# A change to a kernel

A Trainium2 kernel in raw Bass. Each change is traced through the code before it is run; then its result is given, and at the end why.

## The inputs

From the reference program:

~~~python
kernel_name = 'mk_vit_tower_d1_tok_img768_r4_48a25b'
~~~

The reference program's inputs, by name, type and shape:

~~~text
x: float32 [64, 3, 96, 96]
L0_tok_conv_w: float32 [192, 3, 16, 16]
L0_tok_conv_b: float32 [192]
L0_tok_pos_table: float32 [1024, 192]
L0_attn_Wq: float32 [192, 192]
L0_attn_Wk: float32 [192, 192]
L0_attn_bk: float32 [192]
L0_attn_Wv: float32 [192, 192]
L0_attn_bv: float32 [192]
L0_attn_gq: float32 [192]
L0_attn_gk: float32 [192]
L0_attn_Wo: float32 [192, 192]
L0_attn_bo: float32 [192]
L0_ffn_Ws: float32 [192, 9]
L0_ffn_bs: float32 [9]
L0_ffn_W1: float32 [9, 192, 768]
L0_ffn_b1: float32 [9, 768]
L0_ffn_W2: float32 [9, 768, 192]
L0_ffn_b2: float32 [9, 192]
~~~

## The kernel

This version passes the check below. Parts that the changes do not touch are left out, as marked.

~~~python
from contextlib import ExitStack
import concourse.bass as bass
from concourse import mybir
F32 = mybir.dt.float32
I32 = mybir.dt.int32
ALU = mybir.AluOpType
ACT = mybir.ActivationFunctionType
AX = mybir.AxisListType
P = 128
IMAGES, CHANNELS, SIDE = 64, 3, 96
PATCH = 16
GRID = SIDE // PATCH
SEQ = GRID * GRID
TOKENS = IMAGES * SEQ
TILES = TOKENS // P
D = 192
DB = D - P
PIXELS = CHANNELS * PATCH * PATCH
KC = PIXELS // P
HEADS, HD = 12, 16
HEADS_A = P // HD
PAIRS = HEADS // 2
DFF = 768
FC = DFF // P
# ... lines 25 to 36 stand in the diff
K2 = 2 * SEQ
TE = TILES * EXPERTS
POS_TABLE_SIDE = 32
CONSTS = {}
_at = 0
for _name, _n in (("ident", P), ("before", P), ("ones", P), ("first", EXPERTS), ("thresholds", TILES),
# ... lines 43 to 47 left out
def tile_at(i, k):
    return 2 * i + k, k % 2, i + k // 2
def vit_kernel(nc, patches, conv_w, conv_b, pos, w_qkv, w_o, gq, gk, w_router, w1, w1_rest, w2, b2, consts, ids, out):
    packed = nc.dram_tensor("packed_tokens", (GROUPS * P, ROW), F32, kind="Internal").ap()
    v_dram = nc.dram_tensor("v_rows", (TOKENS, D), F32, kind="Internal").ap()
    v_by_image = v_dram.rearrange("(n k) d -> k n d", k=SEQ)
    with ExitStack() as ctx:
        def sb(name, cols, dt=F32):
            return ctx.enter_context(nc.sbuf_tensor(name, [P, cols], dt))
        def sem(name):
            return ctx.enter_context(nc.semaphore(name))
        bank = [ctx.enter_context(nc.psum_tensor(f"bank{i}", [P, 512], F32)) for i in range(8)]
        W1A = sb("W1A", EXPERTS * DFF)
        W1B = sb("W1B", EXPERTS * DFF)
        W2 = sb("W2", EXPERTS * FC * D)
        B2 = sb("B2", EXPERTS * D)
        H = sb("H", TILES * D)
# ... lines 65 to 69 left out
        LOG = sb("LOG", TE)
        KEEP1 = sb("KEEP1", TILES)
# ... lines 72 to 76 left out
        GROUP_EXPERT = sb("GROUP_EXPERT", GROUPS, I32)
        def const(name, rows=P):
# ... lines 79 to 88 left out
        CW = cut(KC * D)
        WQKV = [cut(3 * D) for _ in range(2)]
# ... lines 91 to 96 left out
        XF = [cut(ROW) for _ in range(2)]
        YR = [cut(D) for _ in range(2)]
        OR = [cut(2 * P) for _ in range(2)]
        BASE = [cut(D) for _ in range(4)]
# ... lines 101 to 105 left out
        KR = ring(0, nk)
        SB = ring(2 * nk, ns)
        PR = ring(2 * (nk + ns), ns)
        W1R = ring(0, 2 * DFF)
# ... lines 110 to 118 left out
        GAIN = sb("GAIN", 4)
# ... lines 120 to 127 left out
        CB = sb("CB", D)
        SMALL = sb("SMALL", 16 * TILES)
        SMALLE = sb("SMALLE", 8 * EXPERTS)
        GCMP = sb("GCMP", GROUPS * EXPERTS)
        QA, QB = QK[:, 0:TOKENS], QK[:, TOKENS:2 * TOKENS]
        KA, KB = QK[:, 2 * TOKENS:3 * TOKENS], QK[:, 3 * TOKENS:4 * TOKENS]
# ... lines 134 to 142 stand in the diff
        gains_ready = sem("gains_ready")
        set_up = sem("set_up")
        h_set = sem("h_set")
# ... lines 146 to 168 left out
        scores_done = sem("scores_done")
# ... lines 170 to 185 left out
        ffn_t_done = sem("ffn_t_done")
        ffn_xt = sem("ffn_xt")
        f1_done = sem("f1_done")
        gelu_done = sem("gelu_done")
        xf_copied = sem("xf_copied")
        w1_copied = sem("w1_copied")
# ... lines 192 to 194 left out
        y_used = sem("y_used")
        router_done = sem("router_done")
        log_copied = sem("log_copied")
# ... lines 198 to 203 left out
        groups_ready = sem("groups_ready")
        zeroed = sem("zeroed")
        packed_zeroed = sem("packed_zeroed")
        scattered = sem("scattered")
        xr_in = [sem(f"xr_in{i}") for i in range(2)]
        rows_tagged = sem("rows_tagged")
        slot_rows_in = sem("slot_rows_in")
# ... lines 211 to 213 left out
        y_added = [sem(f"y_added{i}") for i in range(2)]
        base_ready = sem("base_ready")
        out_stored = [sem(f"out_stored{i}") for i in range(4)]
# ... lines 217 to 223 stand in the diff
            first = last + 2 + (tiles - last) % 2
# ... lines 225 to 231 stand in the diff
                    step(i, [first + u - lag for lag in lags])
            for s in range(tiles, end):
                alone(s)
                if after:
                    after(s)
        @block.sync
# ... lines 238 to 254 stand in the diff
            def store_v(t, par):
                sp.wait_ge(v_copied, t + 1)
                sp.dma_start(v_dram[bass.ds(t * P, P)], VST[par]).then_inc(v_stored[par], 16)
            def load_up(e):
                cols = bass.ds(e * DFF, DFF)
                sp.dma_start(W1A[:, cols], w1[:, cols]).then_inc(expert_w_in, 16)
                sp.dma_start(W1B[0:DB + 1, cols], w1_rest[:, cols]).then_inc(expert_w_in, 16)
            def load_down(e):
                cols = bass.ds(e * FC * D, FC * D)
                sp.dma_start(W2[:, cols], w2[:, cols]).then_inc(expert_w_in, 16)
            def v2_load(p, i, k):
                sp.wait_ge(v_stored[0], 16 * (i + (k + 2) // 2 + 1))
                sp.wait_ge(v_stored[1], 16 * (i + (k + 1) // 2 + 1))
                for par in range(2):
                    a = 2 * p + par
                    if k >= 1:
                        sp.wait_ge(vs_ready, a - 1)
                    for copy in range(2):
                        sp.dma_start(V2[par][copy * SEQ:copy * SEQ + SEQ, :].rearrange("p (n d) -> p n d", n=STEP_IMAGES),
                                     v_by_image[:, bass.ds(a * STEP_IMAGES, STEP_IMAGES), :]).then_inc(v2_in[par], 16)
# ... lines 275 to 281 stand in the diff
                if kv is not None:
                    t, par, half = tile_at(i, kv)
                    store_v(t, par)
# ... lines 285 to 289 left out
            two_by_two(sp, load_step, (0, 4, SPREAD_LAG + 2, TILES - EXPERTS), TILES,
                       counts=(TILES, TILES, PAIR_STEPS, EXPERTS))
            sp.dma_start(B2[:], b2).then_inc(expert_w_in, 16)
            for dst, src in ((WO[:, 0:D], w_o[0:P]), (WO[0:DB + 1, D:2 * D], w_o[P:D + 1]),
# ... lines 294 to 316 stand in the diff
            def conv(i, k):
                t, par, half = tile_at(i, k)
                pe.wait_ge(patch_in[par], 16 * (half + 1))
# ... lines 320 to 325 left out
            def transpose_tile(src, dst):
                pe.transpose(dst[:, 0:P], src[:, 0:P], ident)
                return pe.transpose(dst[0:DB, P:2 * P], src[:, P:D], ident)
# ... lines 329 to 340 stand in the diff
                pe.matmul(bank[2][:, 0:2 * D], x[:, 0:P], WQKV[0][:, 0:2 * D], start=True, stop=False)
                pe.matmul(bank[2][:, 0:2 * D], x[0:DB + 1, P:2 * P], WQKV[1][0:DB + 1, 0:2 * D], start=False, stop=True).then_inc(qk_done, 1)
                if k >= 1:
                    pe.wait_ge(v_copied, t)
                pe.matmul(bank[3][:, 0:D], x[:, 0:P], WQKV[0][:, 2 * D:3 * D], start=True, stop=False)
                pe.matmul(bank[3][:, 0:D], x[0:DB + 1, P:2 * P], WQKV[1][0:DB + 1, 2 * D:3 * D], start=False, stop=True).then_inc(v_done, 1)
# ... lines 347 to 356 left out
            def scores(p, par, k):
# ... lines 358 to 363 left out
                for n in range(STEP_IMAGES):
                    for j in range(PAIRS):
                        if j < HEADS_A // 2:
                            at = n * HEADS_A * SEQ + j * K2
                            keys, queries = ka[:, at:at + K2], QA[:, bass.ds(a * STEP_TOKENS + n * SEQ, SEQ)]
                        else:
                            at = n * (HEADS - HEADS_A) * SEQ + (j - HEADS_A // 2) * K2
# ... lines 371 to 374 left out
            def weigh_v(p, par):
# ... lines 376 to 378 left out
                for n in range(STEP_IMAGES):
                    for j in range(PAIRS):
                        at = n * PAIRS + j
                        row = 32 * (j % 4)
# ... lines 383 to 386 left out
            def patch_step(i, ks):
# ... lines 388 to 400 left out
                if k_weigh is not None:
                    weigh_v(tile_at(i, k_weigh)[0], 1)
# ... lines 403 to 411 stand in the diff
                t, par, half = tile_at(i, k)
                pe.wait_ge(or_ready, t + 1)
                if k >= 1:
                    pe.wait_ge(h2_added, t)
# ... lines 416 to 425 stand in the diff
                for c in range(FC):
                    g, at = c // (FC // 2), c % (FC // 2) * P
                    if guard and at == 0:
                        pe.wait_ge(gelu_done, 2 * n - 1 + g)
                    pe.matmul(bank[2 + g][:, at:at + P], first[:, c * P:c * P + P], x[:, 0:P], start=True, stop=False)
                    last = pe.matmul(bank[2 + g][:, at:at + P], rest[0:DB + 1, c * P:c * P + P], x[0:DB + 1, P:2 * P],
                                     start=False, stop=True)
                    if c % (FC // 2) == FC // 2 - 1:
                        last.then_inc(f1_done, 1)
            def ffn_down(n, par, expert, guard):
                if guard:
                    pe.wait_ge(y_used, n - 1)
# ... lines 438 to 443 left out
            def route(t, par, guard):
                if guard:
                    pe.wait_ge(log_copied, t)
                x = XT[par]
                pe.matmul(bank[7][:, 0:EXPERTS], x[:, 0:P], WR[:, 0:EXPERTS], start=True, stop=False)
                pe.matmul(bank[7][:, 0:EXPERTS], x[0:DB + 1, P:2 * P], WR[0:DB + 1, EXPERTS:2 * EXPERTS],
                          start=False, stop=True).then_inc(router_done, 1)
            def mixer_step(i, ks):
                kw, k1, kr, kt, kf, kh = ks
                if kf is not None:
                    t, par, half = tile_at(i, kf)
# ... lines 455 to 468 stand in the diff
                if k1 is not None:
                    t, par, half = tile_at(i, k1)
                    pe.wait_ge(xn2_ready, t + 1)
                    if k1 >= 1:
# ... lines 473 to 479 stand in the diff
                    pe.matmul(bank[0][:, 0:TE], const("before"), onehot, start=True, stop=True)
                    pe.matmul(bank[7][:, 0:TE], const("ones"), onehot, start=True, stop=True).then_inc(ranks_done, 1)
            pe.wait_ge(o_copied, STEPS + 2)
            pe.wait_ge(mixer_w_in, 16 * 5)
            pe.wait_ge(expert_w_in, 16 * (3 * EXPERTS + 1))
            pe.wait_ge(set_up, 6)
            two_by_two(pe, mixer_step, (0, 1, 2, AHEAD, AHEAD + 1, AHEAD + 2), TILES, count_ranks)
            def group_step(i, ks):
                kt, kf, kh = ks
                if kf is not None:
                    n, par, half = tile_at(i, kf)
                    pe.wait_ge(w1_copied, n + 1)
                    ffn_up(TILES + n, par, W1R[par][:, 0:DFF], W1R[par][:, DFF:2 * DFF], True)
# ... lines 493 to 499 stand in the diff
                    ffn_down(TILES + n, par, expert, True)
            pe.wait_ge(groups_ready, 1)
            two_by_two(pe, group_step, (0, 1, 2), GROUPS)
        @block.scalar
        def _(act):
# ... lines 505 to 507 left out
            def exp_scores(p, par, k):
# ... lines 509 to 512 left out
                act.activation(PR[par][0:K2, :], SB[par][0:K2, :], ACT.Exp, scale=HD ** -0.5).then_inc(exp_done, 1)
            def copy_o(p, par):
# ... lines 515 to 517 left out
                act.activation(QB[0:DB, bass.ds(a * STEP_TOKENS, STEP_TOKENS)],
                               bank[6 + par][0:DB, STEP_TOKENS:2 * STEP_TOKENS], ACT.Copy).then_inc(o_copied, 1)
# ... lines 520 to 550 left out
            two_by_two(act, patch_step, (1, 2, 4, SCORE_LAG, WEIGH_LAG), TILES,
                       counts=(TILES,) * 3 + (PAIR_STEPS,) * 2)
# ... lines 553 to 558 left out
            def copy_xf(n, par, guard):
                act.wait_ge(ffn_t_done, n + 1)
                if guard:
                    act.wait_ge(f1_done, 2 * (n - 1))
                copy_xt(XTF[par], bank[4]).then_inc(ffn_xt, 1)
            def mixer_step(i, ks):
                ko, kx, kt, kg = ks
                if ko is not None:
# ... lines 567 to 570 left out
                    act.activation(OR[par][0:DB, P:2 * P], QB[0:DB, bass.ds(t * P, P)], ACT.Copy).then_inc(or_ready, 1)
# ... lines 572 to 574 left out
                if kx is not None:
                    t, par, half = tile_at(i, kx)
                    act.wait_ge(xt1_done, t + 1)
                    if kx >= 2:
                        act.wait_ge(router_done, t - 1)
                    copy_xt(XT[par], bank[1]).then_inc(xt1_copied, 1)
                if kt is not None:
# ... lines 582 to 593 stand in the diff
                    n, par, half = tile_at(i, kg)
                    gelu(TILES + n, par, True)
                if kx is not None:
                    n, par, half = tile_at(i, kx)
                    copy_xf(TILES + n, par, True)
            two_by_two(act, group_step, (0, 1), GROUPS)
        @block.vector
        def _(dve):
            def norm(dst, src, mv, rstd):
                return dve.tensor_scalar(dst, src, mv[:, 0:1], rstd, ALU.subtract, ALU.mult)
            for par in range(2):
                dve.memset(XT[par][DB:DB + 1, P:2 * P], 1.0).then_inc(set_up, 1)
            dve.wait_ge(h_set, 1)
            def attention_step(i, m, k_max, d, k_share):
# ... lines 608 to 612 left out
                if k_max is not None:
                    b = 2 * tile_at(i, k_max)[0] + m
                    dve.wait_ge(scores_done, b + 1)
# ... lines 616 to 619 left out
                if k_max is not None:
                    dve.wait_ge(max_ready, b + 1)
                    dve.tensor_tensor(SB[m][0:K2, :].rearrange("p (m q) -> p m q", q=SEQ),
                                      bank[4 + m][0:K2, 0:NP2 * SEQ].rearrange("p (m q) -> p m q", q=SEQ),
                                      MX[0:K2, :].unsqueeze(2).to_broadcast([K2, NP2, SEQ]), ALU.subtract).then_inc(s_shifted, 1)
                if k_share is not None:
                    dve.wait_ge(denom, 3 * a + 2)
                    dve.tensor_tensor(R2[0:K2, :].rearrange("p (m h) -> p m h", h=2),
                                      RC[0:K2, :].unsqueeze(2).to_broadcast([K2, NP2, 2]),
                                      const("parity", K2).unsqueeze(1).to_broadcast([K2, NP2, 2]), ALU.mult).then_inc(denom, 1)
                    dve.wait_ge(denom, 3 * a + 3)
                    dve.wait_ge(v2_in[d], 32 * (p + 1))
                    dve.tensor_tensor(VS[d][0:K2, :].rearrange("p (m d) -> p m d", d=HD),
                                      V2[d][0:K2, :].rearrange("p (m d) -> p m d", d=HD),
                                      R2[0:K2, :].unsqueeze(2).to_broadcast([K2, 2 * NP2, HD]), ALU.mult).then_inc(vs_ready, 1)
            def patch_step(i, ks):
                kh, kn, ks_, kq, k_max, k_share = ks
                if kn is not None:
# ... lines 638 to 642 left out
                    norm(XN[par], H[:, bass.ds(t * D, D)], MVH[par], RSH[par][:, 0:1]).then_inc(xn_ready, 1)
                if kq is not None:
                    t, par, half = tile_at(i, kq)
                    dve.wait_ge(qk_rstd, t + 1)
# ... lines 647 to 653 stand in the diff
                    dve.tensor_scalar(GM[0:DB, HEADS_A:HEADS], const("heads_b", DB), GAIN[0:DB, 2:3], GAIN[0:DB, 3:4],
                                      ALU.mult, ALU.mult).then_inc(gains_ready, 1)
# ... lines 656 to 663 stand in the diff
                    dve.wait_ge(h_added, t + 1)
                    ride(dve)
                    dve.bn_stats(STH[:, :], H[:, bass.ds(t * D, D)]).then_inc(h_stats, 1)
# ... lines 667 to 681 left out
            two_by_two(dve, patch_step, (0, 1, 2, 3, SCORE_LAG, WEIGH_LAG), TILES,
                       counts=(TILES,) * 4 + (PAIR_STEPS,) * 2)
            def mixer_step(i, ks):
                kw, kn, kl, kh = ks
                if kn is not None:
                    t, par, half = tile_at(i, kn)
                    dve.wait_ge(h2_rstd, t + 1)
                    if kn >= 2:
# ... lines 690 to 699 stand in the diff
                    h = H[:, bass.ds(t * D, D)]
                    dve.tensor_tensor(h, bank[0][:, 0:D], h, ALU.add).then_inc(h2_added, 1)
                    dve.wait_ge(h2_added, t + 1)
                    ride(dve)
                    dve.bn_stats(STH[:, :], h).then_inc(h2_stats, 1)
# ... lines 705 to 710 stand in the diff
                    dve.tensor_tensor(COMMON[:, :, bass.ds(t * (D // 2), D // 2)],
                                      bank[5 + par][:, 0:D].rearrange("p (g n) -> p g n", g=2),
                                      B2[:, 0:D].rearrange("p (g n) -> p g n", g=2), ALU.add).then_inc(y_used, 1)
            steps = [0]
            def then(ins):
                steps[0] += 1
                ins.then_inc(rt, 1)
                dve.wait_ge(rt, steps[0])
            def te(n):
                return RT[:, n * TE:n * TE + TE]
            def by_tile(ap):
                return ap.rearrange("p (t e) -> p t e", e=EXPERTS)
# ... lines 723 to 730 left out
            def per_e(n):
                return SMALLE[:, n * EXPERTS:n * EXPERTS + EXPERTS]
            onehot, scratch, shifted, exped = te(0), te(1), te(2), te(3)
            top, total, prob, inverse, is0, keep, pick = (small(n) for n in range(7))
            counts, running, before = te(4), te(5), te(6)
            def choose():
                dve.wait_ge(log_copied, TILES)
                then(dve.reduce_max(top, by_tile(LOG[:, :]), axis=AX.X))
                dve.tensor_tensor(by_tile(shifted), by_tile(LOG[:, :]), over_e(top), ALU.subtract).then_inc(log_shifted, 1)
                then(dve.tensor_tensor(by_tile(scratch), by_tile(LOG[:, :]), over_e(top), ALU.is_equal))
                then(dve.tensor_tensor(by_tile(scratch), by_tile(scratch), over_t(const("first")), ALU.mult))
                then(dve.reduce_max(pick, by_tile(scratch), axis=AX.X))
                dve.tensor_tensor(by_tile(onehot), over_t(const("first")), over_e(pick), ALU.is_equal).then_inc(chosen, 1)
            def shares():
                dve.wait_ge(log_exp, 1)
                then(dve.reduce_sum(total, by_tile(exped), axis=AX.X))
                then(dve.reciprocal(prob, total))
                then(dve.reciprocal(inverse, prob))
                dve.tensor_copy(is0, by_tile(onehot)[:, :, 0])
                then(dve.tensor_tensor(inverse, prob, inverse, ALU.mult))
                then(dve.tensor_scalar(keep, prob, -1.0, 1.0, ALU.mult, ALU.add))
                then(dve.tensor_tensor(inverse, inverse, keep, ALU.subtract))
                then(dve.tensor_tensor(inverse, inverse, is0, ALU.mult))
                then(dve.tensor_tensor(KEEP1[:, :], keep, inverse, ALU.add))
                then(dve.tensor_tensor(inverse, prob, is0, ALU.mult))
                then(dve.tensor_tensor(SHARE[:, :], prob, inverse, ALU.subtract))
                dve.wait_ge(xn2_saved, TILES)
                rows = XN2.rearrange("p (t w) -> p t w", w=ROW)
                dve.tensor_copy(rows[:, :, D], SHARE[:, :])
                dve.tensor_copy(rows[:, :, D + 1].bitcast(I32), IDS[:, :]).then_inc(rows_tagged, 1)
            def slots():
                dve.wait_ge(ranks_done, 1)
                then(dve.tensor_copy(by_expert(counts), bank[7][:, 0:TE].rearrange("p (t e) -> p e t", e=EXPERTS)))
                then(dve.tensor_tensor_scan(running, const("keep"), counts, 0.0, ALU.mult, ALU.add))
                then(dve.tensor_tensor(before, running, counts, ALU.subtract))
# ... lines 766 to 771 stand in the diff
                then(dve.tensor_tensor(by_expert(before), by_expert(before), per_e(3).unsqueeze(2).to_broadcast([P, EXPERTS, TILES]), ALU.add))
                then(dve.tensor_tensor(by_tile(scratch), bank[0][:, 0:TE].rearrange("p (t e) -> p t e", e=EXPERTS),
# ... lines 774 to 779 stand in the diff
                then(dve.tensor_tensor(cmp, per_e(1)[0:1, :].unsqueeze(1).to_broadcast([1, GROUPS, EXPERTS]),
                                       const("groups", 1).unsqueeze(2).to_broadcast([1, GROUPS, EXPERTS]), ALU.is_le))
# ... lines 782 to 819 stand in the diff
                    dve.wait_ge(y_done, TILES + n + 1)
                    if kh >= 2:
# ... lines 822 to 849 stand in the diff
                    pool.wait_ge(scores_done, a - 1)
                width = HEADS_A * SEQ
                for n in range(STEP_IMAGES):
                    pool.tensor_tensor(KR[par][:, n * width:(n + 1) * width].rearrange("p (h q) -> p h q", q=SEQ),
                                       KA[:, bass.ds(a * STEP_TOKENS + n * SEQ, SEQ)].unsqueeze(1).to_broadcast([P, HEADS_A, SEQ]),
                                       GM[:, 0:HEADS_A].unsqueeze(2).to_broadcast([P, HEADS_A, SEQ]), ALU.mult)
                base, hb = STEP_IMAGES * width, HEADS - HEADS_A
                for n in range(STEP_IMAGES):
                    last = pool.tensor_tensor(KR[par][0:DB, base + n * hb * SEQ:base + (n + 1) * hb * SEQ].rearrange("p (h q) -> p h q", q=SEQ),
                                              KB[0:DB, bass.ds(a * STEP_TOKENS + n * SEQ, SEQ)].unsqueeze(1).to_broadcast([DB, hb, SEQ]),
                                              GM[0:DB, HEADS_A:HEADS].unsqueeze(2).to_broadcast([DB, hb, SEQ]), ALU.mult)
# ... lines 861 to 869 stand in the diff
                    h = H[:, bass.ds(t * D, D)]
                    pool.tensor_tensor(h, h, XN[par], ALU.add).then_inc(h_plus_xn, 1)
                if kh is not None:
                    t, par, half = tile_at(i, kh)
                    if kh >= 1:
# ... lines 875 to 877 left out
                    pool.tensor_scalar(VE[:, 0:1], MVH[par][:, 1:2], EPS, None, ALU.add).then_inc(ve_h, 1)
                    pool.wait_ge(ve_h, t + 1)
                    pool.tensor_tensor(RSH[par][:, :], VE[:, 0:1], NEGHALF[:, 0:1], ALU.pow).then_inc(h_rstd, 1)
                if k_spread is not None:
# ... lines 882 to 888 stand in the diff
                if kq is not None:
                    t, par, half = tile_at(i, kq)
                    if kq >= 1:
                        pool.wait_ge(qk_rstd, t)
                    pool.wait_ge(qk_aggr, t + 1)
                    ride(pool)
# ... lines 895 to 901 stand in the diff
                    t, par, half = tile_at(i, kh)
                    if kh >= 1:
# ... lines 904 to 906 left out
                    pool.tensor_scalar(VE[:, 0:1], MVH[par][:, 1:2], EPS, None, ALU.add).then_inc(ve_h, 1)
                    pool.wait_ge(ve_h, TILES + t + 1)
                    pool.tensor_tensor(RSH[par][:, :], VE[:, 0:1], NEGHALF[:, 0:1], ALU.pow).then_inc(h2_rstd, 1)
                if kx is not None:
# ... lines 911 to 928 stand in the diff
                if kh >= 2:
                    pool.wait_ge(y_added[par], 16 * half)
                pool.tensor_copy(ID[par][:, :], SLOT_ROWS[:, bass.ds(2 * n + 1, 1)].bitcast(I32)).then_inc(id_ready, 1)
                pool.wait_ge(id_ready, n + 1)
                pool.wait_ge(y_scaled, n + 1)
                if kh >= 1:
                    pool.wait_ge(y_added[1 - par], 16 * (half + par))
                ride(pool)
                pool.indirect_dma_start(out, bass.IndirectOffsetOnAxis(ap=ID[par][:, 0:1], axis=0), YR[par], None,
                                        bounds_check=TOKENS - 1, oob_is_err=False,
                                        compute_op=ALU.add).then_inc(y_added[par], 16)
# ... lines 940 to 950 stand in the diff
        a, b = CONSTS[name]
        c[:, a:b] = value
# ... lines 953 to 959 left out
    row = np.arange(P)[:, None]
# ... lines 961 to 964 left out
def _position_rows(np):
    edges = np.arange(1.0 / POS_TABLE_SIDE, 1.0, 1.0 / POS_TABLE_SIDE, dtype=np.float32)
    at = np.searchsorted(edges, np.arange(0.0, 1.0 - 1e-06, 1.0 / GRID, dtype=np.float32), side="right")
    return (at[:, None] * POS_TABLE_SIDE + at).reshape(-1)
def kernel(**inputs):
# ... lines 970 to 978 left out
    w_qkv = np.concatenate([with_row(g["L0_attn_Wq"].T, zero), with_row(g["L0_attn_Wk"].T, g["L0_attn_bk"]),
                            with_row(g["L0_attn_Wv"].T, g["L0_attn_bv"])], axis=1)
    pos = g["L0_tok_pos_table"][_position_rows(np)]
    pos = np.tile(pos, (IMAGES, 1)).reshape(TILES, P, D).transpose(1, 0, 2).reshape(P, TILES * D)
    w1 = g["L0_ffn_W1"].transpose(1, 0, 2).reshape(D, EXPERTS * DFF)
    arrays = {
        "patches": x,
        "conv_w": g["L0_tok_conv_w"].reshape(D, KC, P).transpose(2, 1, 0).reshape(P, KC * D),
        "conv_b": np.tile(g["L0_tok_conv_b"], (P, 1)),
# ... lines 988 to 1007 left out
~~~

## The check

Each version is built for the chip and then run in the instruction-level simulator with its race detector on. The run must end, and the outputs must be finite and agree with the reference within bounds. A version can fail by a data race, a semaphore race, a deadlock, NaN or inf, wrong values, a read of memory that it has not written, or a refusal by the build. The simulator fills memory that was never written with NaN and refuses most reads of bytes that still belong to an earlier tile.

## Change 1, to the kernel above

~~~diff
--- before.py
+++ after.py
@@ -25,12 +25,14 @@
 FH = DFF // 2
 EXPERTS = 9
 EPS = 1e-5
-GROUPS = (TOKENS + EXPERTS * (P - 1)) // P
+GROUPS = (TOKENS + (EXPERTS - 1) * (P - 1)) // P
 AHEAD = 8
+XF_TILES = TILES - AHEAD + 1
 ROW = D + 2
 STEP_IMAGES = 2
-FIRST_ROWS = 3
+ROW_PARTS = ((0, 2), (2, 8), (8, TILES))
 STEPS = IMAGES // STEP_IMAGES
+BASES_FIRST = 12
 PAIR_STEPS = STEPS // 2
 SPREAD_LAG, SCORE_LAG, WEIGH_LAG = 6, 7, 8
 STEP_TOKENS = STEP_IMAGES * SEQ
@@ -134,9 +136,10 @@
         XN2 = QK[:, 2 * TOKENS:2 * TOKENS + TILES * ROW]
         COMMON = QK[:, 0:2 * TOKENS].rearrange("p (g n) -> p g n", g=2)
         consts_in = sem("consts_in")
-        pos_in = [sem(f"pos_in{i}") for i in range(2)]
+        pos_in = [sem(f"pos_in{i}") for i in range(3)]
         gains_in = sem("gains_in")
-        patch_w_in = sem("patch_w_in")
+        conv_w_in = sem("conv_w_in")
+        qkv_w_in = sem("qkv_w_in")
         mixer_w_in = sem("mixer_w_in")
         expert_w_in = sem("expert_w_in")
         patch_in = [sem(f"patch_in{i}") for i in range(2)]
@@ -217,7 +220,7 @@
         block = ctx.enter_context(nc.Block())
         def ride(e):
             e.sem_inc(waited, 1)
-        def two_by_two(e, step, lags, tiles, after=None, counts=None):
+        def two_by_two(e, step, lags, tiles, after=None, counts=None, start=0):
             counts = counts or [tiles] * len(lags)
             last = max(lags)
             end = max(lag + count for lag, count in zip(lags, counts))
@@ -225,7 +228,7 @@
             assert first < tiles <= min(lag + count for lag, count in zip(lags, counts))
             def alone(s):
                 step(0, [s - lag if 0 <= s - lag < count else None for lag, count in zip(lags, counts)])
-            for s in range(first):
+            for s in range(start, first):
                 alone(s)
             with e.Fori(0, (tiles - first) // 2) as i:
                 for u in range(2):
@@ -238,17 +241,18 @@
         def _(sp):
             def h_rows(t0, t1):
                 return slice(t0 * D, t1 * D)
+            def load_rows(part):
+                t0, t1 = ROW_PARTS[part]
+                sp.dma_start(H[:, h_rows(t0, t1)], pos[:, h_rows(t0, t1)]).then_inc(pos_in[part], 16)
             sp.dma_start(PT[0], patches[0]).then_inc(patch_in[0], 16)
-            sp.dma_start(CW, conv_w).then_inc(patch_w_in, 16)
+            sp.dma_start(CW, conv_w).then_inc(conv_w_in, 16)
+            sp.dma_start(CB[:], conv_b).then_inc(pos_in[0], 16)
+            load_rows(0)
             sp.dma_start(PT[1], patches[1]).then_inc(patch_in[1], 16)
-            sp.dma_start(CB[:], conv_b).then_inc(pos_in[0], 16)
-            sp.dma_start(H[:, h_rows(0, FIRST_ROWS)], pos[:, h_rows(0, FIRST_ROWS)]).then_inc(pos_in[0], 16)
             sp.dma_start(CST[:], consts).then_inc(consts_in, 16)
-            sp.dma_start(WQKV[0], w_qkv[0:P]).then_inc(patch_w_in, 16)
-            sp.dma_start(WQKV[1][0:DB + 1], w_qkv[P:D + 1]).then_inc(patch_w_in, 16)
-            for row, g in enumerate((gq, gk)):
-                sp.dma_start(GAIN[:, row:row + 1], g[0:P]).then_inc(gains_in, 16)
-                sp.dma_start(GAIN[0:DB, 2 + row:3 + row], g[P:D]).then_inc(gains_in, 16)
+            sp.dma_start(WQKV[0], w_qkv[0:P]).then_inc(qkv_w_in, 16)
+            sp.dma_start(WQKV[1][0:DB + 1], w_qkv[P:D + 1]).then_inc(qkv_w_in, 16)
+            load_rows(1)
             def load_patch(t, par):
                 sp.wait_ge(conv_done, t - 1)
                 sp.dma_start(PT[par], patches[bass.ds(t, 1)].rearrange("a p n -> (a p) n")).then_inc(patch_in[par], 16)
@@ -275,7 +279,10 @@
             def load_step(i, ks):
                 kp, kv, k2, ke = ks
                 if kp == 4:
-                    sp.dma_start(H[:, h_rows(FIRST_ROWS, TILES)], pos[:, h_rows(FIRST_ROWS, TILES)]).then_inc(pos_in[1], 16)
+                    load_rows(2)
+                    for row, g in enumerate((gq, gk)):
+                        sp.dma_start(GAIN[:, row:row + 1], g[0:P]).then_inc(gains_in, 16)
+                        sp.dma_start(GAIN[0:DB, 2 + row:3 + row], g[P:D]).then_inc(gains_in, 16)
                 if kp is not None and kp >= 2:
                     t, par, half = tile_at(i, kp)
                     load_patch(t, par)
@@ -294,23 +301,28 @@
                              (WR[:, 0:EXPERTS], w_router[0:P]), (WR[0:DB + 1, EXPERTS:2 * EXPERTS], w_router[P:D + 1])):
                 sp.dma_start(dst, src).then_inc(mixer_w_in, 16)
             sp.dma_start(IDS[:], ids).then_inc(mixer_w_in, 16)
+            def store_base(t):
+                sp.wait_ge(base_ready, t + 1)
+                sp.dma_start(out[t * P:t * P + P], BASE[t % 4]).then_inc(out_stored[t % 4], 16)
+            for t in range(BASES_FIRST):
+                store_base(t)
             sp.wait_ge(scattered, 16 * TILES)
-            sp.wait_ge(ffn_t_done, TILES)
+            sp.wait_ge(ffn_t_done, XF_TILES)
             for r in range(2):
                 sp.dma_start(XF[r], packed[r * P:r * P + P]).then_inc(xr_in[r], 16)
             sp.dma_start(SLOT_ROWS[:, :].rearrange("p (g w) -> p g w", w=2),
                          packed.rearrange("(g p) w -> p g w", p=P)[:, :, D:ROW]).then_inc(slot_rows_in, 16)
-            for t in range(TILES):
-                sp.wait_ge(base_ready, t + 1)
-                sp.dma_start(out[t * P:t * P + P], BASE[t % 4]).then_inc(out_stored[t % 4], 16)
-            with sp.Fori(0, (GROUPS - 2) // 2) as i:
-                for u in range(2):
-                    sp.wait_ge(ffn_t_done, TILES + 2 * i + u + 1)
-                    sp.dma_start(XF[u], packed[bass.ds((2 * i + u + 2) * P, P)]).then_inc(xr_in[u], 16)
+            for t in range(BASES_FIRST, TILES):
+                store_base(t)
+            def load_group(i, ks):
+                n, par, half = tile_at(i, ks[0])
+                sp.wait_ge(ffn_t_done, TILES + n - 1)
+                sp.dma_start(XF[par], packed[bass.ds(n * P, P)]).then_inc(xr_in[par], 16)
+            two_by_two(sp, load_group, (0,), GROUPS, start=2)
             for ring4 in range(4):
                 sp.wait_ge(out_stored[ring4], 16 * len(range(ring4, TILES, 4)))
             for par in range(2):
-                sp.wait_ge(y_added[par], 16 * GROUPS // 2)
+                sp.wait_ge(y_added[par], 16 * len(range(par, GROUPS, 2)))
         @block.tensor
         def _(pe):
             ident = const("ident")
@@ -329,12 +341,17 @@
             def transpose_xn(i, k):
                 t, par, half = tile_at(i, k)
                 pe.wait_ge(xn_ready, t + 1)
+                if k == 0:
+                    pe.wait_ge(consts_in, 16)
                 if k >= 3:
                     pe.wait_ge(qkT_copied, t - 2)
                 transpose_tile(XN[par], bank[1]).then_inc(xt_transposed, 1)
             def project(i, k):
                 t, par, half = tile_at(i, k)
                 pe.wait_ge(xt_copied, t + 1)
+                if k == 0:
+                    pe.wait_ge(qkv_w_in, 32)
+                    pe.wait_ge(set_up, 2)
                 if k >= 1:
                     pe.wait_ge(qk_normed, t)
                 x = XT[par]
@@ -403,9 +420,7 @@
                 if kx is not None:
                     transpose_xn(i, kx)
             pe.sem_inc(qkT_done, 2)
-            pe.wait_ge(consts_in, 16)
-            pe.wait_ge(patch_w_in, 48)
-            pe.wait_ge(set_up, 2)
+            pe.wait_ge(conv_w_in, 16)
             two_by_two(pe, patch_step, (0, 4, 2, 1, SCORE_LAG, WEIGH_LAG), TILES,
                        counts=(TILES,) * 4 + (PAIR_STEPS,) * 2)
             def project_o(i, k):
@@ -416,10 +431,10 @@
                 o = OR[par]
                 pe.matmul(bank[0][:, 0:D], o[:, 0:P], WO[:, 0:D], start=True, stop=False)
                 pe.matmul(bank[0][:, 0:D], o[0:DB + 1, P:2 * P], WO[0:DB + 1, D:2 * D], start=False, stop=True).then_inc(w_done, 1)
-            def ffn_transpose(n, par, guard):
+            def ffn_transpose(n, rows, guard):
                 if guard:
                     pe.wait_ge(ffn_xt, n)
-                transpose_tile(XF[par], bank[4]).then_inc(ffn_t_done, 1)
+                transpose_tile(rows, bank[4]).then_inc(ffn_t_done, 1)
             def ffn_up(n, par, first, rest, guard):
                 pe.wait_ge(ffn_xt, n + 1)
                 x = XTF[par]
@@ -455,14 +470,17 @@
                     ffn_up(t, par, W1A, W1B, kf >= 1)
                 if kt is not None:
                     t, par, half = tile_at(i, kt)
-                    pe.wait_ge(xf_copied, t + 1)
-                    ffn_transpose(t, par, kt >= 1)
+                    if kt < XF_TILES:
+                        pe.wait_ge(xf_copied, t + 1)
+                        ffn_transpose(t, XF[par], kt >= 1)
+                    else:
+                        ffn_transpose(t, XN2[:, t * ROW:t * ROW + D], True)
+                if kw is not None:
+                    project_o(i, kw)
                 if kr is not None:
                     t, par, half = tile_at(i, kr)
                     pe.wait_ge(xt1_copied, t + 1)
                     route(t, par, kr >= 1)
-                if kw is not None:
-                    project_o(i, kw)
                 if kh is not None:
                     t, par, half = tile_at(i, kh)
                     ffn_down(t, par, 0, kh >= 2)
@@ -473,7 +491,7 @@
                         pe.wait_ge(xt1_copied, t)
                     transpose_tile(XR[par], bank[1]).then_inc(xt1_done, 1)
             def count_ranks(s):
-                if s == TILES + 2:
+                if s == TILES + 1:
                     pe.wait_ge(chosen, 1)
                     onehot = RT[:, 0:TE]
                     pe.wait_ge(h2_added, TILES)
@@ -493,7 +511,7 @@
                 if kt is not None:
                     n, par, half = tile_at(i, kt)
                     pe.wait_ge(xr_in[par], 16 * (half + 1))
-                    ffn_transpose(TILES + n, par, True)
+                    ffn_transpose(TILES + n, XF[par], True)
                 if kh is not None:
                     n, par, half = tile_at(i, kh)
                     expert = pe.value_load(GROUP_EXPERT[0:1, bass.ds(n, 1)], min_val=0, max_val=EXPERTS - 1)
@@ -582,12 +600,12 @@
                     t, par, half = tile_at(i, kt)
                     copy_xf(t, par, kt >= 2)
             def exp_logits(s):
-                if s == TILES + 1:
+                if s == TILES + 2:
                     act.wait_ge(log_shifted, 1)
                     act.activation(RT[:, 3 * TE:4 * TE], RT[:, 2 * TE:3 * TE], ACT.Exp).then_inc(log_exp, 1)
             act.wait_ge(o_copied, STEPS + 2)
             act.wait_ge(set_up, 6)
-            two_by_two(act, mixer_step, (0, 1, AHEAD, AHEAD + 1), TILES, exp_logits)
+            two_by_two(act, mixer_step, (0, 2, AHEAD + 1, AHEAD + 2), TILES, exp_logits)
             def group_step(i, ks):
                 kx, kg = ks
                 if kg is not None:
@@ -647,7 +665,7 @@
                     dve.wait_ge(qkT_done, t + 1)
                     norm(QKN[par][:, 0:D], bank[2][:, 0:D], MVQK[par][:, 0:2], RSQK[par][:, 0:1])
                     norm(QKN[par][:, D:2 * D], bank[2][:, D:2 * D], MVQK[par][:, 2:4], RSQK[par][:, 1:2]).then_inc(qk_normed, 1)
-                if kh == FIRST_ROWS:
+                if kh == 4:
                     dve.wait_ge(consts_in, 16)
                     dve.wait_ge(gains_in, 64)
                     dve.tensor_scalar(GM[:, 0:HEADS_A], const("heads_a"), GAIN[:, 0:1], GAIN[:, 1:2], ALU.mult, ALU.mult)
@@ -656,8 +674,10 @@
                 attention_step(i, 0, k_max, 1, k_share)
                 if kh is not None:
                     t, par, half = tile_at(i, kh)
-                    if kh == FIRST_ROWS:
-                        dve.wait_ge(h_set, 2)
+                    if kh in (2, 4, 6, 8):
+                        dve.wait_ge(h_set, t // 2 + 1)
+                    elif kh == 10:
+                        dve.wait_ge(h_set, TILES // 2)
                     dve.wait_ge(conv_done, t + 1)
                     h = H[:, bass.ds(t * D, D)]
                     dve.tensor_tensor(h, bank[0][:, 0:D], h, ALU.add).then_inc(h_added, 1)
@@ -690,10 +710,6 @@
                         dve.wait_ge(xt1_done, t - 1)
                         dve.wait_ge(xn2_saved, t - 1)
                     norm(XR[par], H[:, bass.ds(t * D, D)], MVH[par], RSH[par][:, 0:1]).then_inc(xn2_ready, 1)
-                if kl is not None:
-                    t, par, half = tile_at(i, kl)
-                    dve.wait_ge(router_done, t + 1)
-                    dve.tensor_copy(LOG[:, bass.ds(t * EXPERTS, EXPERTS)], bank[7][:, 0:EXPERTS]).then_inc(log_copied, 1)
                 if kw is not None:
                     t, par, half = tile_at(i, kw)
                     dve.wait_ge(w_done, t + 1)
@@ -705,6 +721,16 @@
                     dve.wait_ge(h2_stats, t + 1)
                     ride(dve)
                     dve.bn_aggr(MVH[par][:, :], STH[:, :]).then_inc(h2_aggr, 1)
+                if kl is not None:
+                    t, par, half = tile_at(i, kl)
+                    dve.wait_ge(router_done, t + 1)
+                    dve.tensor_copy(LOG[:, bass.ds(t * EXPERTS, EXPERTS)], bank[7][:, 0:EXPERTS]).then_inc(log_copied, 1)
+                if kl == TILES - 1:
+                    choose()
+                if kh == TILES - AHEAD:
+                    slots()
+                    shares()
+                    group_experts()
                 if kh is not None:
                     t, par, half = tile_at(i, kh)
                     dve.wait_ge(y_done, t + 1)
@@ -766,6 +792,7 @@
                 then(dve.tensor_tensor(by_expert(scratch), by_expert(running)[:, :, TILES - 1].unsqueeze(2).to_broadcast([P, EXPERTS, TILES]),
                                        const("thresholds").unsqueeze(1).to_broadcast([P, EXPERTS, TILES]), ALU.is_gt))
                 then(dve.reduce_sum(per_e(0), by_expert(scratch), axis=AX.X))
+                then(dve.memset(per_e(0)[:, 0:1], 0.0))
                 then(dve.tensor_tensor_scan(per_e(1), const("ones")[:, 0:EXPERTS], per_e(0), 0.0, ALU.mult, ALU.add))
                 then(dve.tensor_tensor(per_e(2), per_e(1), per_e(0), ALU.subtract))
                 then(dve.tensor_scalar(per_e(3), per_e(2), float(P), None, ALU.mult))
@@ -774,6 +801,8 @@
                                        before.rearrange("p (e t) -> p t e", t=TILES), ALU.add))
                 then(dve.tensor_tensor(scratch, scratch, onehot, ALU.mult))
                 then(dve.reduce_sum(top, by_tile(scratch), axis=AX.X))
+                then(dve.tensor_scalar(pick, by_tile(onehot)[:, :, 0], float(GROUPS * P), None, ALU.mult))
+                then(dve.tensor_tensor(top, top, pick, ALU.add))
                 dve.tensor_copy(SLOT[:, :], top).then_inc(slots_ready, 1)
             def group_experts():
                 cmp = GCMP[0:1, :].rearrange("p (g e) -> p g e", e=EXPERTS)
@@ -782,38 +811,44 @@
                 then(dve.reduce_sum(SMALL[0:1, 8 * TILES:8 * TILES + GROUPS], cmp, axis=AX.X))
                 dve.tensor_scalar(GROUP_EXPERT[0:1, :], SMALL[0:1, 8 * TILES:8 * TILES + GROUPS], float(EXPERTS - 1), None,
                                   ALU.min).then_inc(groups_ready, 1)
-            def routing(s):
-                for part, at in ((choose, TILES + 1), (shares, TILES + 2), (slots, TILES + 3), (group_experts, TILES + 4)):
-                    if s == at:
-                        part()
+            def copy_w1(n, par, guard):
+                expert = dve.value_load(GROUP_EXPERT[0:1, bass.ds(n, 1)], min_val=0, max_val=EXPERTS - 1)
+                if guard:
+                    dve.wait_ge(f1_done, 2 * (TILES + n - 1))
+                cols = bass.ds(expert * DFF, DFF)
+                dve.tensor_copy(W1R[par][:, 0:DFF], W1A[:, cols])
+                dve.tensor_copy(W1R[par][0:DB + 1, DFF:2 * DFF], W1B[0:DB + 1, cols]).then_inc(w1_copied, 1)
+            def base(t):
+                if t >= 4:
+                    dve.wait_ge(out_stored[t % 4], 16 * (t // 4))
+                dve.scalar_tensor_tensor(out=BASE[t % 4].rearrange("p (g n) -> p g n", g=2),
+                                         in0=COMMON[:, :, t * (D // 2):(t + 1) * (D // 2)], scalar=KEEP1[:, t:t + 1],
+                                         in1=H[:, t * D:t * D + D].rearrange("p (g n) -> p g n", g=2),
+                                         op0=ALU.mult, op1=ALU.add).then_inc(base_ready, 1)
+            def after_routing(s):
+                if s == TILES + 3:
+                    dve.wait_ge(groups_ready, 1)
+                    dve.wait_ge(packed_zeroed, 16)
+                    for n in range(2):
+                        copy_w1(n, n, False)
+                if s >= TILES + 4:
+                    saved = s - AHEAD - 1
+                    dve.wait_ge(y_used, saved)
+                    first = 4 * (s - TILES - 4) if s < TILES + 8 else saved - 1
+                    for t in range(first, min(first + 4, saved)):
+                        base(t)
             dve.wait_ge(h_plus_xn, TILES)
             dve.wait_ge(mixer_w_in, 16 * 5)
             dve.wait_ge(o_copied, STEPS + 2)
             for par in range(2):
                 dve.memset(OR[par][DB:DB + 1, P:2 * P], 1.0).then_inc(set_up, 1)
                 dve.memset(XTF[par][DB:DB + 1, P:2 * P], 1.0).then_inc(set_up, 1)
-            two_by_two(dve, mixer_step, (0, 1, 2, AHEAD + 2), TILES, routing)
-            def copy_w1(n, par):
-                expert = dve.value_load(GROUP_EXPERT[0:1, bass.ds(n, 1)], min_val=0, max_val=EXPERTS - 1)
-                dve.wait_ge(f1_done, 2 * (TILES + n - 1))
-                cols = bass.ds(expert * DFF, DFF)
-                dve.tensor_copy(W1R[par][:, 0:DFF], W1A[:, cols])
-                dve.tensor_copy(W1R[par][0:DB + 1, DFF:2 * DFF], W1B[0:DB + 1, cols]).then_inc(w1_copied, 1)
-            dve.wait_ge(groups_ready, 1)
-            for n in range(2):
-                copy_w1(n, n)
-            for t in range(TILES):
-                if t >= 4:
-                    dve.wait_ge(out_stored[t % 4], 16 * (t // 4))
-                dve.scalar_tensor_tensor(out=BASE[t % 4].rearrange("p (g n) -> p g n", g=2),
-                                         in0=COMMON[:, :, t * (D // 2):(t + 1) * (D // 2)], scalar=KEEP1[:, t:t + 1],
-                                         in1=H[:, t * D:t * D + D].rearrange("p (g n) -> p g n", g=2),
-                                         op0=ALU.mult, op1=ALU.add).then_inc(base_ready, 1)
+            two_by_two(dve, mixer_step, (0, 1, 2, AHEAD + 2), TILES, after_routing)
             def group_step(i, ks):
                 kw, kh = ks
                 if kw is not None:
                     n, par, half = tile_at(i, kw)
-                    copy_w1(n, par)
+                    copy_w1(n, par, True)
                 if kh is not None:
                     n, par, half = tile_at(i, kh)
                     expert = dve.value_load(GROUP_EXPERT[0:1, bass.ds(n, 1)], min_val=0, max_val=EXPERTS - 1)
@@ -822,28 +857,18 @@
                         dve.wait_ge(y_added[par], 16 * half)
                     dve.tensor_tensor(YR[par], bank[5 + par][:, 0:D], B2[:, bass.ds(expert * D, D)], ALU.add).then_inc(y_used, 1)
                     dve.wait_ge(y_used, TILES + n + 1)
+                    if kh == 0:
+                        dve.wait_ge(slot_rows_in, 16)
                     dve.tensor_scalar(YR[par], YR[par], SLOT_ROWS[:, bass.ds(n * 2, 1)], None, ALU.mult).then_inc(y_scaled, 1)
-            dve.wait_ge(slot_rows_in, 16)
-            for n in range(2):
-                group_step(0, [n + 2, n])
-            with dve.Fori(0, (GROUPS - 4) // 2) as i:
-                for u in range(2):
-                    group_step(i, [4 + u, 2 + u])
-            for n in range(GROUPS - 2, GROUPS):
-                group_step(0, [None, n])
+            two_by_two(dve, group_step, (0, 2), GROUPS, start=2)
         @block.gpsimd
         def _(pool):
             pool.memset(NEGHALF[:, :], -0.5).then_inc(zeroed, 1)
-            pool.memset(SB[0][:, 0:D + 1], 0.0).then_inc(zeroed, 1)
-            pool.memset(SB[0][:, D + 1:ROW].bitcast(I32), TOKENS).then_inc(zeroed, 1)
             def add_bias(t0, t1):
                 h = H[:, t0 * D:t1 * D].rearrange("p (t d) -> p t d", d=D)
                 pool.tensor_tensor(h, h, CB[:, :].unsqueeze(1).to_broadcast([P, t1 - t0, D]), ALU.add).then_inc(h_set, 1)
             pool.wait_ge(pos_in[0], 32)
-            add_bias(0, FIRST_ROWS)
-            pool.wait_ge(zeroed, 3)
-            pool.dma_start(packed.rearrange("(g p) d -> p g d", p=P),
-                           SB[0][:, 0:ROW].unsqueeze(1).to_broadcast([P, GROUPS, ROW])).then_inc(packed_zeroed, 16)
+            add_bias(0, 2)
             def spread(p, par, k):
                 a = 2 * p + par
                 if k >= 1:
@@ -861,9 +886,6 @@
                 last.then_inc(kr_ready, 1)
             def patch_step(i, ks):
                 kh, kq, kx, k_spread = ks
-                if kh == 1:
-                    pool.wait_ge(pos_in[1], 16)
-                    add_bias(FIRST_ROWS, TILES)
                 if kx is not None:
                     t, par, half = tile_at(i, kx)
                     pool.wait_ge(xn_ready, t + 1)
@@ -882,7 +904,6 @@
                     p = tile_at(i, k_spread)[0]
                     if k_spread == 0:
                         pool.wait_ge(gains_ready, 1)
-                        pool.wait_ge(packed_zeroed, 16)
                     pool.wait_ge(qkT_copied, p + 3)
                     for par in range(2):
                         spread(p, par, k_spread)
@@ -895,7 +916,21 @@
                     pool.tensor_scalar(VE[:, 1:3], MVQK[par].rearrange("p (j s) -> p j s", s=2)[:, :, 1], EPS, None, ALU.add).then_inc(ve_qk, 1)
                     pool.wait_ge(ve_qk, t + 1)
                     pool.tensor_tensor(RSQK[par][:, :], VE[:, 1:3], NEGHALF[:, 0:2], ALU.pow).then_inc(qk_rstd, 1)
+                if kh is not None and kh <= 7:
+                    t = 2 * kh + 2
+                    for part in (1, 2):
+                        if t == ROW_PARTS[part][0]:
+                            pool.wait_ge(pos_in[part], 16)
+                    add_bias(t, t + 2)
             two_by_two(pool, patch_step, (0, 2, 1, SPREAD_LAG), TILES, counts=(TILES,) * 3 + (PAIR_STEPS,))
+            def zero_packed():
+                zeros = KR[0][:, 0:ROW]
+                pool.wait_ge(scores_done, STEPS)
+                pool.memset(zeros[:, 0:D + 1], 0.0).then_inc(zeroed, 1)
+                pool.memset(zeros[:, D + 1:ROW].bitcast(I32), TOKENS).then_inc(zeroed, 1)
+                pool.wait_ge(zeroed, 3)
+                pool.dma_start(packed.rearrange("(g p) d -> p g d", p=P),
+                               zeros.unsqueeze(1).to_broadcast([P, GROUPS, ROW])).then_inc(packed_zeroed, 16)
             def mixer_step(i, ks):
                 kh, kx, kf = ks
                 if kh is not None:
@@ -911,18 +946,22 @@
                     t, par, half = tile_at(i, kx)
                     pool.wait_ge(xn2_ready, t + 1)
                     pool.tensor_copy(XN2[:, bass.ds(t * ROW, D)], XR[par]).then_inc(xn2_saved, 1)
+                if kh == 3:
+                    zero_packed()
                 if kf is not None:
                     t, par, half = tile_at(i, kf)
                     pool.wait_ge(xn2_saved, t + 1)
                     if kf >= 2:
                         pool.wait_ge(ffn_t_done, t - 1)
                     pool.tensor_copy(XF[par][:, 0:D], XN2[:, bass.ds(t * ROW, D)]).then_inc(xf_copied, 1)
-            two_by_two(pool, mixer_step, (0, 1, AHEAD - 1), TILES)
+            two_by_two(pool, mixer_step, (0, 1, AHEAD - 1), TILES, counts=(TILES, TILES, XF_TILES))
+            pool.wait_ge(packed_zeroed, 16)
             pool.wait_ge(slots_ready, 1)
             pool.wait_ge(rows_tagged, 1)
             for t in range(TILES):
                 pool.indirect_dma_start(packed, bass.IndirectOffsetOnAxis(ap=SLOT[:, t:t + 1], axis=0),
-                                        XN2[:, t * ROW:(t + 1) * ROW], None).then_inc(scattered, 16)
+                                        XN2[:, t * ROW:(t + 1) * ROW], None,
+                                        bounds_check=GROUPS * P - 1, oob_is_err=False).then_inc(scattered, 16)
             def group_step(i, ks):
                 kh, = ks
                 n, par, half = tile_at(i, kh)
@@ -940,11 +979,7 @@
             pool.wait_ge(slot_rows_in, 16)
             for ring4 in range(4):
                 pool.wait_ge(out_stored[ring4], 16 * len(range(ring4, TILES, 4)))
-            for n in range(2):
-                group_step(0, [n])
-            with pool.Fori(0, (GROUPS - 2) // 2) as i:
-                for u in range(2):
-                    group_step(i, [2 + u])
+            two_by_two(pool, group_step, (0,), GROUPS)
 def _consts(np):
     c = np.zeros((P, NCONST), np.float32)
     def put(name, value):
~~~

### Trace

1. Hunks in order.
- Constants: GROUPS, XF_TILES, ROW_PARTS, BASES_FIRST.
- Semaphores: three `pos_in`, `conv_w_in`, `qkv_w_in`.
- `two_by_two`: gains `start`.
- SP: load order, gains at `kp == 4`, twelve early BASE stores, `load_group`, final `y_added` counts.
- PE: weight waits moved, transposes from XN2 for tiles 11 to 17, `project_o` before `route`, `count_ranks` at step 19.
- ACT: lags (0, 2, 9, 10), exp at step 20.
- DVE: `h_set` waits, log copy moved, routing inside `mixer_step`, expert 0 dropped from slots, W1R copies and BASE inside the mixer tail.
- Pool: bias by pairs, `zero_packed` in KR[0], bounds on the scatter, loops by `two_by_two`.

2. Counts. TOKENS = 2304, TILES = 18, GROUPS = (2304 + 1016)//128 = 25, which is odd.
- SP `load_group`, lag 0: first = 0+2+1 = 3. Step 2 is alone, then 11 trips cover 3 to 24.
- DVE lags (0, 2): first = 5. Steps 2, 3, 4 are alone, 10 trips cover 5 to 24, and 25 and 26 finish groups 23 and 24.
- Pool: 0 to 2 alone, then 3 to 24.
- `len(range(par, 25, 2))` gives 13 and 12, the true counts. Parity is kept, since each trip advances two.

3. Are 25 groups enough? `memset(per_e(0)[:, 0:1], 0.0)` removes expert 0's groups. Eight experts need at most 25. An expert 0 token gets top + 3200, above the bound 3199, and is dropped with `oob_is_err=False`. Its SHARE was prob - prob*1 = 0, so nothing is lost. In `is_le`, expert 0 counts 0 <= g always, so group 0 names expert 1 or later. The numbers agree.

4. H rows. Pool adds bias to (0,2) first, then kh 0..7 adds pairs 2..17. Its first is 8, so `kh <= 7` never appears in the loop (k = 8, 9). The `h_set` total is 9. DVE waits 2, 3, 4, 5 at kh 2, 4, 6, 8, covering rows to 9. `kh == 10` is its first loop trip and waits 9. Could this hang? Pool step 3 needs `pos_in[2]`, issued by SP at kp 4 after `conv_done` 2, which does not need pool step 3. DVE step 9 already needs pool's step 8 statistics, so step 7's bias adds no cycle.

5. Removed `zeroed` wait: does `pow` read NEGHALF unordered? `pool.wait_ge(ve_h, t + 1)` stands before `pow`, and it waits for a later Pool instruction than the memset. Each core has its own partitions and takes instructions in order, so the wait covers the memset.

6. Weights. CW is waited before conv. `transpose_xn` waits `consts_in` at k 0 (step 1), and `project` waits `qkv_w_in` 32 and `set_up` 2 at k 0 (step 2). GM waits `gains_in` 64 at kh 4, before spread at step 6.

7. `zero_packed` in KR[0]: `scores_done` 32 covers all reads. `zeroed` reaches 1+2 = 3 before the DMA. W1R overlays KR, and DVE waits `packed_zeroed` 16 before `copy_w1`. SB and PR under W1R are dead by `o_copied` 34. Pool also waits `packed_zeroed` before scattering.

8. PE reads XN2 with no `xn2_saved` wait. Is that a race? Tiles 11 to 15 need 16 saves. DVE waits `xn2_saved` t-1 = 16 before `xn2_ready` 18, which PE takes at k1 = 17 in step 18, before kt 11 in step 19. Tiles 16 and 17 need 18 saves. `shares()` waits 18 at DVE step 20, before `y_used` 11. PE at step 23 (kh 13) waits `y_used` 12, and kt 16 comes at step 24. That chain closes both. The tag columns D and D+1 are outside the read. SP overwrites XF only after `ffn_t_done` 11, the last XF transpose, tile 10.
- In the PE loop (steps 12 to 17) kt is 4 or 5 and t reaches 9, so the Python branch is correct; 10 is alone. Pool's XF count 11 ends at step 17, and its loop also ends there.

9. Routing order.
- PE step 19 routes tile 17 before `ffn_down(9)`, whose wait is `y_used` 8, met at DVE step 18.
- DVE step 19 copies the log and runs `choose`; PE then takes `chosen` and writes banks 0 and 7. Both are free by `h2_added` 18 and `log_copied` 18.
- ACT step 20 needs only PE step 19, then exp.
- DVE step 20 runs slots, shares and group_experts on `ranks_done` and `log_exp`. No cycle.
- `slots` reuses scratch, top and pick; shares uses none of them, and onehot and exped are kept. Each new instruction is wrapped in `then`.

10. ACT lag change. At step s, kx = s-2 needs PE step s-1's transpose, kt = s-9 needs a transpose from PE step s-1, and kg = s-10 needs `ffn_up` from PE step s-1. PE step s then waits on ACT's step s. `project_o` before `route` waits `h2_added` from DVE step s-1, and DVE takes w before router. Orders match. The hidden gelu guards cannot be checked.

11. BASE. At DVE s = 22, 23, 24, 25 the tiles are 0-3, 4-7, 8-11, 12-15, with saved 13, 14, 15, 16. At s = 26 tile 16, at s = 27 tile 17. All 18 are made once, and `y_used` saved is exactly the increments already issued. `base(15)` needs store 11, inside the first 12. `base(16)` needs store 12, after the scatters; these need slots and tags from step 20 only. Pool waits every store before accumulating. BASE is cut after XF, YR and OR in one sequence, so it does not overlap the live OR or XF; the lines that define `cut` are left out.

12. W1R first copies come at step 21, after `groups_ready`. PE reads W1R only after `w1_copied`. Group 2's copy waits `f1_done` 38, the end of group 0's reads. RT's place is left out, but its reads end before step 21.

13. The riskiest new access is PE's read of XN2 tiles 16 and 17, closed by `dve.wait_ge(xn2_saved, TILES)` ahead of the `y_used` increments PE waits for. No fault follows from the printed lines; what remains is the unseen aliasing and guards. The forecast is a pass.

Verdict before the run: it passes the check (chance of passing: 85 in 100).

### Result

The version passed the check.

## Why change 1 passed

A near version deadlocked:

~~~text
DeadlockException: Deadlock detected!
simulate(): machine quiescent with 5 timeline(s) still parked — deadlock:
  Core 0: DVE waits for PE, PE waits for DVE.
  The program has branches, so an instruction said to be still to come may never run.
  Core 0: DVE is stuck at I-5701 (FusedRegOps, just before kernel.py:818): f1_done (Sem158) is 32 and must be >= 34. PE I-1993 (Matmult, kernel.py:446) would add 1, but comes 13 instructions after I-1978, where PE is stuck; 17 more instructions would add to it.
[cut]
~~~

From that version to this one:

~~~diff
--- before.py
+++ after.py
@@ -812,7 +812,8 @@
                 dve.tensor_scalar(GROUP_EXPERT[0:1, :], SMALL[0:1, 8 * TILES:8 * TILES + GROUPS], float(EXPERTS - 1), None,
                                   ALU.min).then_inc(groups_ready, 1)
-            def copy_w1(n, par):
+            def copy_w1(n, par, guard):
                 expert = dve.value_load(GROUP_EXPERT[0:1, bass.ds(n, 1)], min_val=0, max_val=EXPERTS - 1)
-                dve.wait_ge(f1_done, 2 * (TILES + n - 1))
+                if guard:
+                    dve.wait_ge(f1_done, 2 * (TILES + n - 1))
                 cols = bass.ds(expert * DFF, DFF)
                 dve.tensor_copy(W1R[par][:, 0:DFF], W1A[:, cols])
@@ -830,5 +831,5 @@
                     dve.wait_ge(packed_zeroed, 16)
                     for n in range(2):
-                        copy_w1(n, n)
+                        copy_w1(n, n, False)
                 if s >= TILES + 4:
                     saved = s - AHEAD - 1
@@ -848,5 +849,5 @@
                 if kw is not None:
                     n, par, half = tile_at(i, kw)
-                    copy_w1(n, par)
+                    copy_w1(n, par, True)
                 if kh is not None:
                     n, par, half = tile_at(i, kh)
~~~

The easiest place to break was the move of the first two `copy_w1` calls from after the mixer into `after_routing` at DVE step 21. The line that keeps it right is `if guard:` above the `f1_done` wait, with `copy_w1(n, n, False)` at the call.

The near version waits there. For n = 0 it needs `f1_done` 2 * (18 + 0 - 1) = 34, which is tile 16's `ffn_up` at PE step 25. DVE at step 21 has issued only 12 `y_used` increments (its `kh` is 11). PE reaches step 24, runs `ffn_up(15)` and brings `f1_done` to 32, and then `ffn_down(14)` asks for `y_used` 13. DVE would give that only at step 22. The message prints exactly 32 against 34, with DVE and PE waiting for each other. It does not name PE's wait, which is likely this one.

Dropping the wait is safe. Mixer `ffn_up` reads W1A and W1B, so W1R has no PE reader before group 0. The older contents, `zero_packed`'s source in KR[0] among them, are covered by `packed_zeroed` 16 and `o_copied` 34. From group 2 on, the guard is True and asks for 38, the end of group 0's reads. The rule comes from the code: a wait must not need an increment that depends on the waiter's own later work.

On a chip. No chip run of this version is shown, and a pass in the simulator leaves that open.

The trace in hindsight. The forecast was right. Steps 7 and 12 close the memory side of the early W1R copies, but no step tests the dropped `f1_done` wait or says that keeping it would deadlock, so the main risk was closed only in part.

Step 9 is false in "`y_used` 8, met at DVE step 18": `kh` = 7 gives the eighth increment at DVE step 17. Its conclusion survives. The other recounted numbers agree, including 25 groups, XN2's 16 and 18 saves, and the BASE ranges.

Step 10's gelu guards, step 11's placement of BASE and step 12's placement of RT rested on left-out lines. The pass settles these for the simulator only.

To carry over. When a buffer fill moves from after a pipelined loop into its tail, recompute each wait it carries at the new step, and check whether the awaited increment needs a later step of the waiting engine. If such a wait is dropped, show that the buffer has no earlier reader left to protect.
